# A change to a kernel

A Trainium2 kernel in raw Bass. Each change is traced through the code before it is run; then its result is given, and at the end why.

## The inputs

The reference program's inputs, by name, type and shape:

~~~text
x: float32 [16, 512, 512]
cond_2048: float32 [16, 1024]
mask_BxS_ik0: int32 [16, 512]
mask_BxSx1_fk1: float32 [16, 512, 1]
L0_cond_norm_scale: float32 [512]
L0_cond_norm_bias: float32 [512]
L0_cond_Wq: float32 [512, 512]
L0_cond_bq: float32 [512]
L0_cond_Wk: float32 [512, 512]
L0_cond_bk: float32 [512]
L0_cond_Wv: float32 [512, 512]
L0_cond_bv: float32 [512]
L0_cond_film_emb_W: float32 [1024, 1024]
L0_cond_film_emb_b: float32 [1024]
L0_cond_film_norm_scale: float32 [512]
L0_cond_film_norm_bias: float32 [512]
L0_cond_film_out_W: float32 [512, 512]
L0_cond_film_out_b: float32 [512]
L1_cond_ln_w: float32 [512]
L1_cond_ln_b: float32 [512]
L1_cond_Wq: float32 [512, 512]
L1_cond_bq: float32 [512]
L1_cond_Wk: float32 [512, 512]
L1_cond_bk: float32 [512]
L1_cond_Wv: float32 [512, 512]
L1_cond_bv: float32 [512]
L1_cond_W_emb: float32 [1024, 1024]
L1_cond_b_emb: float32 [1024]
L1_cond_ln2_w: float32 [512]
L1_cond_ln2_b: float32 [512]
L1_cond_W_out: float32 [512, 512]
L1_cond_b_out: float32 [512]
~~~

## The kernel

This version passes the check below. Parts that the changes do not touch are left out, as marked.

~~~python
from contextlib import ExitStack
import concourse.bass as bass
from concourse import mybir
F32, F16, BF16, I32 = mybir.dt.float32, mybir.dt.float16, mybir.dt.bfloat16, mybir.dt.int32
ALU = mybir.AluOpType
ACT = mybir.ActivationFunctionType
AX = mybir.AxisListType
P = 128
B, T, D, E = 16, 512, 512, 1024
NT, NC, NE = T // P, D // P, E // P
HEADS = (16, 8)
EPS = 1e-5
XS = 2048.0
PS = 16384.0
ROOT = 22.63
MASKED = -3.0e38
WK, WQ, WV, WO = range(4)
HI, LO = 0, 1
G, LNB, FS, FB, BK, BE = 0, 4, 8, 12, 16, 20
NV = 28
PRODUCTS = ((HI, HI), (HI, LO), (LO, HI))
PROJ, TR, TAIL = 0, 3, 5
def build(nc, x, cond, mask0, mask1, w, vec, out):
    with ExitStack() as ctx:
        def sb(name, shape, dt):
            return ctx.enter_context(nc.sbuf_tensor(name, shape, dt))
        def sem(name):
            return ctx.enter_context(nc.semaphore(name))
        wsp = [sb(f"wsp{L}", [P, 4, 2, NC, D], F16) for L in range(2)]
# ... lines 30 to 42 left out
        vtmp = sb("vtmp", [P, 2, D], F32)
        z = sb("z", [P, 3, T], F32)
        th = sb("th", [P, 2, T], F32)
        madd = sb("madd", [P, T], F32)
        bc = [sb(f"bc{L}", [P, 3, D], F32) for L in range(2)]
        diag = [sb(f"diag{L}", [P, D], BF16) for L in range(2)]
        ident = sb("ident", [P, P], F32)
        rows = sb("rows", [2 * NV, P], F32)
        cols = sb("cols", [P, 2 * NV], F32)
        embT = sb("embT", [P, NE, B], F32)
        tab = [sb(f"tab{L}", [P, B, 12], F32) for L in range(2)]
        film_t = sb("film_t", [P, 2, NC, B], F32)
        vms = sb("vms", [P, NT], F32)
        ghs = sb("ghs", [P, 8], F32)
        sc = [sb(f"sc{L}", [P, 40], F32) for L in range(2)]
        gs = sb("gs", [P, 4, NC], F32)
        gabs = sb("gabs", [P, NC], F32)
        kam = sb("kam", [P, 2, NC], F32)
        bkp = sb("bkp", [P, 2, NC], F32)
# ... lines 62 to 79 left out
        ps = ctx.enter_context(nc.psum_tensor("ps", [P, 8, 512], F32))
        AM, AR, S, INV = 0, 6, 12, 18
        CK, CQ, CV, CO, EPSY = 24, 25, 26, 27, 28
        TMP = 30
        FILM, VAL = 4, 5
        def raw(m):
            return wsp[1][:, m].rearrange("p a k n -> p (a k n)").bitcast(F32).rearrange("p (k n) -> p k n", k=NC)
        stage = (xr[1][:, :, :], xin[1][:, :, :])
        def wraw(L, m):
            return raw(m) if L == 0 else stage[m % 2]
        def quarter(i):
            return stage[i % 2].rearrange("p t n -> p (t n)").rearrange("p (k n) -> p k n", k=NE)
        s_x, s_rows, s_bc, s_small, s_mask, s_zero = sem("s_x"), sem("s_rows"), sem("s_bc"), sem("s_small"), sem("s_mask"), sem("s_zero")
        s_w0 = [sem(f"s_w0_{m}") for m in range(4)]
        s_stage = [sem("s_stageA"), sem("s_stageB")]
        s_store = [sem(f"s_store{t}") for t in range(NT)]
# ... lines 96 to 101 stand in the diff
        act_xhi, act_kf, act_ke, act_khi, act_qe, act_qhi, act_vhi = (sem(f"act_{n}") for n in ("xhi", "kf", "ke", "khi", "qe", "qhi", "vhi"))
        act_ahi, act_yh, act_z, act_th, act_hhi = (sem(f"act_{n}") for n in ("ahi", "yh", "z", "th", "hhi"))
        dve_xst, dve_xag, dve_xvar, dve_xh, dve_xlo = (sem(f"dve_{n}") for n in ("xst", "xag", "xvar", "xh", "xlo"))
        dve_kmax, dve_ksum, dve_klo, dve_kb, dve_kb1 = (sem(f"dve_{n}") for n in ("kmax", "ksum", "klo", "kb", "kb1"))
        dve_q, dve_qmax, dve_qs, dve_rq, dve_qlo = (sem(f"dve_{n}") for n in ("q", "qmax", "qs", "rq", "qlo"))
        dve_v, dve_vlo, dve_af, dve_alo = (sem(f"dve_{n}") for n in ("v", "vlo", "af", "alo"))
        dve_yst, dve_yag, dve_yvar, dve_ynb = (sem(f"dve_{n}") for n in ("yst", "yag", "yvar", "ynb"))
        dve_h, dve_o = sem("dve_h"), sem("dve_o")
        pool_vm, pool_gh, pool_km, pool_kn, pool_qs, pool_qn, pool_xr, pool_xstd, pool_ystd, pool_madd, pool_hlo = (
            sem(f"pool_{n}") for n in ("vm", "gh", "km", "kn", "qs", "qn", "xr", "xstd", "ystd", "madd", "hlo"))
        def c1(L, j):
            return sc[L][:, j:j + 1]
# ... lines 114 to 119 left out
        def reused(u, n):
            return not (isinstance(u, int) and u < n)
# ... lines 122 to 125 left out
        def _(sp):
            for t in range(NT):
                sp.sem_inc(s_store[t], 16)
            sp.dma_start(xin[0][:, :, :], x_rows[0]).then_inc(s_x, 16)
            for L in range(2):
                r = NV * L
# ... lines 132 to 138 stand in the diff
                    sp.dma_start(vtmp[0:B, 1, :], mask1).then_inc(s_small, 16)
                    sp.dma_start(z[0:B, 0:2, :].rearrange("p a n -> p (a n)"), cond).then_inc(s_small, 16)
                    sp.dma_start(madd[:, :].bitcast(I32), mask0[0:1, :].to_broadcast((P, T))).then_inc(s_mask, 16)
                    for L in range(2):
                        for j, name in enumerate(("bq", "bv", "bo")):
                            sp.dma_start(bc[L][:, j, :], vec[L][name].rearrange("(a n) -> a n", a=1).to_broadcast((P, D))).then_inc(s_bc, 16)
            def load_mask(u, L, b, tests):
                n0 = count(sp, 4 * u)
                n1 = count(sp, tests)
                sp.wait_ge(s_rows, 16 * 12)
                sp.wait_ge(pool_km, n0)
                sp.wait_ge(dve_kb, n1)
                if L == 1:
                    sp.dma_start(madd[:, :], mask1[bass.ds(b, 1), :].to_broadcast((P, T))).then_inc(s_mask, 16)
# ... lines 153 to 161 left out
            def load_stage(j):
                k = j - 2
                if 0 <= k < 4:
                    sp.wait_ge(pe_film, k + 1)
                elif 4 <= k < 8:
                    sp.wait_ge(act_whi, k + 1)
                    sp.wait_ge(dve_wlo, k + 1)
                    if k < 7:
                        sp.wait_ge(pe_bias, k)
                elif k >= 8:
                    sp.wait_ge(pe_film, k - 3)
                if 4 <= j < 8:
                    sp.dma_start(stage[j % 2], w[1][j - 4].rearrange("(k p) n -> p k n", p=P)).then_inc(s_stage[j % 2], 16)
                else:
                    L, q = (0, j) if j < 4 else (1, j - 8)
# ... lines 177 to 182 stand in the diff
                load_stage(j)
            load_mask(2, 1, 0, 2)
            def store(b, u):
                for t in range(NT):
                    n = count(sp, 4 * u + t + 1)
                    sp.wait_ge(s_rows, 16 * 12)
                    sp.wait_ge(dve_o, n)
                    sp.dma_start(out_rows[b][:, t, :], xr[1][:, t, :]).then_inc(s_store[t], 16)
            with sp.Fori(1, B - 1) as i:
# ... lines 192 to 201 left out
        def _(pool):
            def tt(o, a, b, op):
                return nc.gpsimd.tensor_tensor(o, a, b, op)
# ... lines 205 to 222 left out
            def bounds(L, js):
                for j in js:
                    pool.wait_ge(dve_am, 5 * L + j + 1)
                    pool.partition_all_reduce(c1(L, AR + j), c1(L, AM + j), P, bass.bass_isa.ReduceOp.max).then_inc(pool_am, 1)
            def mask_add(u, L):
# ... lines 228 to 230 left out
                if L == 0:
                    pool.tensor_scalar(madd[:, :], madd[:, :].bitcast(I32), 1.0, MASKED, ALU.is_equal, ALU.mult).then_inc(pool_madd, 1)
                else:
                    pool.tensor_scalar(madd[:, :], madd[:, :], 1.0, 1.0e6, ALU.subtract, ALU.mult).then_inc(pool_madd, 1)
            def x_std(u):
                pool.wait_ge(dve_xvar, u + 1)
                tt(xr_std[:, :], xvar[:, :], mhalf[:, :], ALU.pow).then_inc(pool_xstd, 1)
            def prepare(u, L, b):
                x_std(u)
                mask_add(u, L)
            def residual(u, L, b, t):
# ... lines 242 to 250 stand in the diff
                    if c == 0:
                        pool.wait_ge(pool_madd, u + 1)
                    tt(kf[:, c, :], kf[:, c, :], madd[:, :], ALU.add).then_inc(pool_km, 1)
                def key_norm(c):
# ... lines 255 to 258 left out
                    pool.tensor_scalar(kf[:, c, :], kf[:, c, :], rk[:, c:c + 1], PS, ALU.mult, ALU.mult).then_inc(pool_kn, 1)
                def query_shift(t):
                    pool.wait_ge(dve_qmax, 4 * u + t + 1)
                    tt(heads(qf[:, t, :], A[0]), heads(qf[:, t, :], A[0]), per_head(nqmax[:, t], A[0]), ALU.add).then_inc(pool_qs, 1)
                def query_norm(t):
                    pool.wait_ge(dve_rq, 4 * u + t + 1)
                    pool.wait_ge(act_qe, 4 * u + t + 1)
                    tt(heads(qf[:, t, :], A[0]), heads(qf[:, t, :], A[0]), per_head(rq[:, t], A[0]), ALU.mult).then_inc(pool_qn, 1)
                def h_lo(c):
                    pool.wait_ge(act_hhi, 4 * v + c + 1)
                    tt(hT[:, LO, c, :], z[:, c % 3, :], hT[:, HI, c, :], ALU.subtract).then_inc(pool_hlo, 1)
                def y_std(t):
# ... lines 271 to 292 stand in the diff
                    if not late:
                        residual(u, *A, 0)
                        residual(u, *A, 1)
# ... lines 296 to 304 left out
                if A:
                    if N:
                        x_std(u + 1)
                    key_mask(3)
                if Bu:
                    y_std(2)
# ... lines 311 to 318 stand in the diff
                    key_norm(1)
                    query_shift(1)
                    key_norm(2)
# ... lines 322 to 332 left out
                if Bu:
                    h_lo(2)
                    h_lo(3)
# ... lines 336 to 353 stand in the diff
                step(2 * i + 1, (0, i + 1), (1, i - 1), (1, i))
            step(30, (1, 14), (0, 15), None)
            prepare(31, 1, 15)
            step(31, (1, 15), (1, 14), None)
            step(32, None, (1, 15), None)
        @block.scalar
        def _(act):
            def split_weights(L, ms):
                for m in ms:
                    act.wait_ge(dve_scale, 4 * L + m + 1)
                    if L == 1:
                        act.wait_ge(pe_bias, 3)
                        act.wait_ge(dve_wlo, 4)
                    for k in range(NC):
                        last = nc.scalar.activation(wsp[L][:, m, HI, k, :], wraw(L, m)[:, k, :], ACT.Copy, scale=gs[:, m, k:k + 1])
                    last.then_inc(act_whi, 1)
            def prepare(u):
                for j in range(NC):
                    act.wait_ge(pe_xt, 4 * u + j + 1)
# ... lines 373 to 384 stand in the diff
                            act.wait_ge(pe_kt, 4 * u)
                    bias = kbias if A[0] == 0 else bkp[:, 1]
                    nc.scalar.activation(kf[:, c, :], ps[:, PROJ + c % 3, :], ACT.Identity, bias=bias[:, c:c + 1],
                                         scale=c1(A[0], CK)).then_inc(act_kf, 1)
                def key_exp(c):
                    act.wait_ge(dve_kmax, 4 * u + c + 1)
                    nc.scalar.activation(kf[:, c, :], kf[:, c, :], ACT.Exp, bias=nkmax[:, c:c + 1],
                                         accum_out=ksum[:, c:c + 1]).then_inc(act_ke, 1)
                def y_norm(t):
                    act.wait_ge(dve_ynb, 4 * v + t + 1)
                    if t == 0 and reused(u, 2):
                        act.wait_ge(pe_yt, 4 * v)
                    nc.scalar.activation(yh[:, t, :], ps[:, TAIL + (1 + t) % 3, :], ACT.Identity, bias=ynb[:, t:t + 1],
                                         scale=yr_std[:, t:t + 1]).then_inc(act_yh, 1)
# ... lines 399 to 401 left out
                def film_in(c):
# ... lines 403 to 407 left out
                    nc.scalar.activation(z[:, c % 3, :], ps[:, TR + c % 2, :], ACT.Identity, bias=ghs[:, 4 + c:5 + c],
                                         scale=ghs[:, c:c + 1]).then_inc(act_z, 1)
# ... lines 410 to 436 left out
                if Bu:
# ... lines 438 to 440 left out
                    nc.scalar.activation(As[:, HI, :], af[:, :], ACT.Copy).then_inc(act_ahi, 1)
                if A:
                    key_exp(0)
                    keys(1)
                    key_exp(1)
                    keys(2)
                if Bu:
                    y_norm(0)
                if A:
                    key_exp(2)
                    keys(3)
                if Bu:
                    y_norm(1)
# ... lines 454 to 459 stand in the diff
                    query_exp(0)
                    query_exp(1)
                if Bu:
# ... lines 463 to 491 left out
                    h_hi(3)
                if A:
                    v_hi(2)
# ... lines 495 to 515 stand in the diff
                step(2 * i + 1, (0, i + 1), (1, i - 1), (1, i))
            step(30, (1, 14), (0, 15), None)
            prepare(31)
            step(31, (1, 15), (1, 14), None)
            step(32, None, (1, 15), None)
        @block.vector
        def _(dve):
            ts, stt, tt = nc.vector.tensor_scalar, nc.vector.scalar_tensor_tensor, nc.vector.tensor_tensor
            steps = [0]
            def link(ins):
                steps[0] += 1
                ins.then_inc(dve_pro, 1)
                dve.wait_ge(dve_pro, steps[0])
            def power(L, src, j):
                bits = c1(L, TMP).bitcast(I32)
                link(ts(c1(L, TMP), src, 2.0 ** -20, None, ALU.max))
# ... lines 532 to 586 stand in the diff
                link(ins)
                for c in range(NC):
                    ts(tab[L][:, :, 4 + c], film_t[:, 0, c, :], cols[:, c0 + FS + c:c0 + FS + c + 1], 0.5, ALU.mult, ALU.mult)
                    ins = stt(film_t[:, 1, c, :], film_t[:, 0, c, :], cols[:, c0 + FB + c:c0 + FB + c + 1], film_t[:, 1, c, :], ALU.mult, ALU.add)
                link(ins)
                for c in range(NC):
                    ins = ts(tab[L][:, :, 8 + c], film_t[:, 1, c, :], 0.5, None, ALU.mult)
                link(ins)
                a, b = film_t[:, 0, :, :].rearrange("p c b -> p b c"), film_t[:, 1, :, :].rearrange("p c b -> p b c")
                gain, shift = tab[L][:, :, 4:8], tab[L][:, :, 8:12]
                link(stt(a, gain, -1.0, gain, ALU.mult, ALU.max))
                link(stt(b, shift, -1.0, shift, ALU.mult, ALU.max))
                link(ts(film_t[:, 1, :, :], film_t[:, 1, :, :], 2.0, None, ALU.mult))
                link(stt(film_t[:, 0, :, :], film_t[:, 0, :, :], 2.0 * ROOT, film_t[:, 1, :, :], ALU.mult, ALU.add))
                nc.vector.reduce_max(c1(L, AM + FILM), film_t[:, 0, :, :].rearrange("p c b -> p (c b)"), AX.X).then_inc(dve_am, 1)
                dve.wait_ge(pool_am, 5 * L + 5)
                power(L, c1(L, AR + FILM), FILM)
                link(ts(tab[L][:, :, 4:12], tab[L][:, :, 4:12], c1(L, S + FILM), None, ALU.mult))
                tt(c1(L, CO), c1(L, INV + WO), c1(L, INV + FILM), ALU.mult).then_inc(dve_film, 1)
                dve.wait_ge(dve_film, L + 1)
# ... lines 607 to 618 left out
            def x_norm(u, L, t):
                if t == 0:
                    dve.wait_ge(pool_xstd, u + 1)
                    if reused(u, 1):
                        dve.wait_ge(pe_xt, 4 * u)
                ts(xh[:, t, :], xin[L][:, t, :], xmv[:, t, 0:1], xr_std[:, t:t + 1], ALU.subtract, ALU.mult).then_inc(dve_xh, 1)
            def x_lo(u, j):
                dve.wait_ge(act_xhi, 4 * u + j + 1)
                stt(xT[:, LO, j, :], ps[:, TR + j % 2, :], 1.0, xT[:, HI, j, :], ALU.mult, ALU.subtract).then_inc(dve_xlo, 1)
            def all_masked(u, b):
                dve.wait_ge(pool_madd, u + 1)
                nc.vector.reduce_max(nan0[:, 0:1], madd[:, :], AX.X).then_inc(dve_kb1, 1)
                dve.wait_ge(dve_kb1, 2 * b + 1)
# ... lines 632 to 638 stand in the diff
                    if stats:
                        dve.wait_ge(dve_xst, 4 * u + 8)
                    nc.vector.reduce_max(nkmax[:, c:c + 1], kf[:, c, :], AX.X, negate=True).then_inc(dve_kmax, 1)
                def y_stats(t):
                    dve.wait_ge(pe_y, 4 * v + t + 1)
                    nc.vector.bn_stats(ybs[:, t, :], ps[:, TAIL + (1 + t) % 3, :]).then_inc(dve_yst, 1)
# ... lines 645 to 649 left out
                    ts(yvar[:, t:t + 1], ymv[:, t, 1:2], c1(Bu[0], EPSY), None, ALU.add).then_inc(dve_yvar, 1)
# ... lines 651 to 711 left out
                if N:
                    x_stats(u + 1, *N, 2, v)
                    x_stats(u + 1, *N, 3, v)
                if Bu:
                    y_stats(1)
                if A:
                    key_max(2, stats=bool(N))
                if N:
# ... lines 720 to 722 left out
                    y_stats(2)
                if A:
# ... lines 725 to 730 stand in the diff
                    y_stats(3)
                if A:
# ... lines 733 to 766 left out
                    q_lo(1)
                    v_lo(3)
# ... lines 769 to 776 stand in the diff
                    q_lo(2)
                    q_lo(3)
                if Bu:
                    output(1)
                if N:
# ... lines 782 to 785 left out
                if N:
                    if N[0] == 0:
                        all_masked(u + 1, N[1])
                    x_lo(u + 1, 2)
# ... lines 790 to 844 stand in the diff
        def _(pe):
            mm = nc.tensor.matmul
            def prepare(u):
                for j in range(NC):
                    x_transpose(u, j)
            def x_transpose(u, j):
# ... lines 851 to 854 left out
                elif reused(u, 1):
                    pe.wait_ge(dve_qlo, 4 * u - 1 + j)
# ... lines 857 to 864 stand in the diff
                        pe.wait_ge(s_stage[m % 2], 16 * (3 + m // 2))
                    pe.wait_ge(dve_bias, L + 1)
                    W = wraw(L, m)
                    if m == WK:
                        for c in range(NC):
                            for k in range(NC):
                                last = mm(ps[:, TAIL, c:c + 1], W[:, k, P * c:P * c + P], af[:, P * k:P * k + 1],
                                          start=(k == 0), stop=(k == NC - 1))
                    else:
# ... lines 874 to 882 stand in the diff
                        for k in range(NE):
# ... lines 884 to 890 stand in the diff
                    for a, b in PRODUCTS:
                        for k in range(NC):
                            last = mm(ps[:, bank, :], stationary(a, k), moving(b, k), start=(n == 0), stop=(n == 11))
                            n += 1
                    return last
                def keys(c):
                    if c == 0:
                        pe.wait_ge(dve_xlo, 4 * u + 4)
                        pe.wait_ge(dve_wlo, 4 * A[0] + 1)
# ... lines 900 to 904 left out
                    W = wsp[A[0]][:, WK]
                    product(PROJ + c % 3, lambda a, k: W[:, a, k, P * c:P * c + P], lambda b, k: xT[:, b, k, :]).then_inc(pe_k, 1)
                def queries(t):
# ... lines 908 to 913 left out
                    W = wsp[A[0]][:, WQ]
                    product(PROJ + (4 + t) % 3, lambda a, k: xT[:, a, k, P * t:P * t + P], lambda b, k: W[:, b, k, :]).then_inc(pe_q, 1)
                def values(t):
# ... lines 917 to 922 left out
                    W = wsp[A[0]][:, WV]
                    product(PROJ + (8 + t) % 3, lambda a, k: xT[:, a, k, P * t:P * t + P], lambda b, k: W[:, b, k, :]).then_inc(pe_v, 1)
                def attention():
# ... lines 926 to 930 left out
                    for c in range(NC):
                        n = 0
                        for a, b in PRODUCTS:
                            for t in range(NT):
                                last = mm(ps[:, TAIL, P * c:P * c + P], st[:, a, t, P * c:P * c + P], mv[:, b, t, P * c:P * c + P],
# ... lines 936 to 938 left out
                def ys(t):
# ... lines 940 to 947 left out
                    for c in range(NC):
                        for n, (a, b) in enumerate(PRODUCTS):
                            last = mm(ps[:, TAIL + (1 + t) % 3, P * c:P * c + P], qT[:, a, c, P * t:P * t + P], As[:, b, P * c:P * c + P],
                                      start=(n == 0), stop=(n == 2))
                    last.then_inc(pe_y, 1)
                def y_transpose(c):
# ... lines 954 to 960 left out
                    for t in range(NT):
                        last = nc.tensor.transpose(ps[:, TR + c % 2, P * t:P * t + P], yh[:, t, P * c:P * c + P], ident[:, :])
                    last.then_inc(pe_yt, 1)
                def k_transpose(t):
# ... lines 965 to 970 left out
                    for c in range(NC):
                        last = nc.tensor.transpose(ps[:, TR + t % 2, P * c:P * c + P], kf[:, c, P * t:P * t + P], ident[:, :])
                    last.then_inc(pe_kt, 1)
                def q_transpose(c):
# ... lines 975 to 980 left out
                    for t in range(NT):
                        last = nc.tensor.transpose(ps[:, TR + c % 2, P * t:P * t + P], qf[:, t, P * c:P * c + P], ident[:, :])
                    last.then_inc(pe_qt, 1)
                def output(t):
# ... lines 985 to 991 left out
                    W = wsp[Bu[0]][:, WO]
# ... lines 993 to 997 left out
                if A:
                    keys(1)
                if Bu:
                    ys(0)
                if A:
                    keys(2)
                if Bu:
                    ys(1)
                if A:
# ... lines 1007 to 1012 stand in the diff
                    ys(3)
                if A:
# ... lines 1015 to 1024 left out
                if A:
                    values(0)
                    values(1)
                    k_transpose(0)
                    k_transpose(1)
                    values(2)
                    k_transpose(2)
                    k_transpose(3)
# ... lines 1033 to 1040 stand in the diff
                    q_transpose(2)
                    q_transpose(3)
                if Bu:
                    output(1)
                if N:
# ... lines 1046 to 1049 left out
                if N:
                    x_transpose(u + 1, 2)
                    x_transpose(u + 1, 3)
                if Bu:
                    output(3)
# ... lines 1055 to 1081 stand in the diff
                step(2 * i + 1, (0, i + 1), (1, i - 1), (1, i))
            step(30, (1, 14), (0, 15), None)
            prepare(31)
            step(31, (1, 15), (1, 14), None)
            step(32, None, (1, 15), None)
# ... lines 1087 to 1112 left out
~~~

## The check

Each version is built for the chip and then run in the instruction-level simulator with its race detector on. The run must end, and the outputs must be finite and agree with the reference within bounds. A version can fail by a data race, a semaphore race, a deadlock, NaN or inf, wrong values, a read of memory that it has not written, or a refusal by the build. The simulator fills memory that was never written with NaN and refuses most reads of bytes that still belong to an earlier tile.

## Change 1, to the kernel above

~~~diff
--- before.py
+++ after.py
@@ -96,6 +96,7 @@
         pool_const, dve_pro, act_pro, pool_pro, pe_pro = sem("pool_const"), sem("dve_pro"), sem("act_pro"), sem("pool_pro"), sem("pe_pro")
         pe_bias, pe_film, act_whi, dve_wlo, dve_film = sem("pe_bias"), sem("pe_film"), sem("act_whi"), sem("dve_wlo"), sem("dve_film")
         dve_am, pool_am, dve_scale, dve_bias = sem("dve_am"), sem("pool_am"), sem("dve_scale"), sem("dve_bias")
+        dve_keys, dve_emb, dve_fcopy = sem("dve_keys"), sem("dve_emb"), sem("dve_fcopy")
         dve_prep = sem("dve_prep")
         pe_xt, pe_k, pe_q, pe_v, pe_kt, pe_qt = (sem(f"pe_{n}") for n in ("xt", "k", "q", "v", "kt", "qt"))
         pe_at, pe_y, pe_yt, pe_o = (sem(f"pe_{n}") for n in ("at", "y", "yt", "o"))
@@ -132,7 +133,7 @@
                 for name, n in (("g", 4), ("lnb", 4), ("fs", 4), ("fb", 4), ("bk", 4), ("be", 8)):
                     sp.dma_start(rows[r:r + n, :], vec[L][name].rearrange("(r p) -> r p", p=P)).then_inc(s_rows, 16)
                     r += n
-            for m in range(4):
+            for m in (WK, WQ, WV):
                 sp.dma_start(raw(m), w[0][m].rearrange("(k p) n -> p k n", p=P)).then_inc(s_w0[m], 16)
                 if m == 0:
                     sp.dma_start(vtmp[0:B, 0, :].bitcast(I32), mask0).then_inc(s_small, 16)
@@ -177,6 +178,7 @@
                     sp.dma_start(quarter(j), w[L][4].rearrange("(k p) n -> p k n", p=P)[:, :, 256 * q:256 * q + 256]).then_inc(s_stage[j % 2], 16)
             load_stage(0)
             load_stage(1)
+            sp.dma_start(raw(WO), w[0][WO].rearrange("(k p) n -> p k n", p=P)).then_inc(s_w0[WO], 16)
             load_x(1, 0)
             load_mask(1, 0, 1, 1)
             for j in range(2, 12):
@@ -242,9 +244,8 @@
                 if L == 1:
                     pool.wait_ge(s_store[t], 16 * (b + 1))
                 tt(xr[L][:, t, :], xin[L][:, t, :], bc[L][:, 2, :], ALU.add).then_inc(pool_xr, 1)
-            def step(u, A, Bu, N, between=None):
+            def step(u, A, Bu, N, extra={}):
                 late = Bu is not None and A is not None and A[0] == Bu[0]
-                u_is_0 = Bu is None
                 v = u - 1
                 def key_mask(c):
                     pool.wait_ge(act_kf, 4 * u + c + 1)
@@ -271,22 +272,10 @@
                     pool.wait_ge(dve_yvar, 4 * v + t + 1)
                     tt(yr_std[:, t:t + 1], yvar[:, t:t + 1], mhalf[:, 0:1], ALU.pow).then_inc(pool_ystd, 1)
                 if A:
-                    if u_is_0:
-                        pool.wait_ge(dve_prep, 1)
-                        pool.wait_ge(s_bc, 16 * 6)
-                    else:
-                        pool.wait_ge(dve_prep, A[0] + 1)
-                        pool.wait_ge(act_vhi, 4 * u)
-                        pool.wait_ge(dve_vlo, 4 * u)
-                    pool.tensor_copy(vms[:, :], tab[A[0]][:, bass.ds(A[1], 1), 0:4].rearrange("p a c -> p (a c)")).then_inc(pool_vm, 1)
-                if Bu:
-                    pool.wait_ge(dve_film, Bu[0] + 1)
-                    if reused(u, 2):
-                        pool.wait_ge(act_z, 4 * v)
-                    pool.tensor_copy(ghs[:, :], tab[Bu[0]][:, bass.ds(Bu[1], 1), 4:12].rearrange("p a c -> p (a c)")).then_inc(pool_gh, 1)
-                if A:
                     if A[0] == 0:
                         pool.wait_ge(s_x, 16 * (A[1] + 1))
+                    if Bu is None:
+                        pool.wait_ge(s_bc, 16 * 6)
                     if reused(u, 2) and not late:
                         pool.wait_ge(dve_o, 4 * v)
                     key_mask(0)
@@ -311,8 +300,23 @@
                 if A:
                     if not late:
                         residual(u, *A, 3)
+                if "keys" in extra:
+                    extra["keys"]()
                 if Bu:
                     y_std(3)
+                if A:
+                    if Bu is None:
+                        pool.wait_ge(dve_prep, 1)
+                    else:
+                        pool.wait_ge(dve_prep, A[0] + 1)
+                        pool.wait_ge(act_vhi, 4 * u)
+                        pool.wait_ge(dve_vlo, 4 * u)
+                    pool.tensor_copy(vms[:, :], tab[A[0]][:, bass.ds(A[1], 1), 0:4].rearrange("p a c -> p (a c)")).then_inc(pool_vm, 1)
+                if Bu:
+                    pool.wait_ge(dve_film, Bu[0] + 1)
+                    if reused(u, 2):
+                        pool.wait_ge(act_z, 4 * v)
+                    pool.tensor_copy(ghs[:, :], tab[Bu[0]][:, bass.ds(Bu[1], 1), 4:12].rearrange("p a c -> p (a c)")).then_inc(pool_gh, 1)
                 if A:
                     query_shift(0)
                     key_norm(0)
@@ -336,18 +340,18 @@
                 if A:
                     if N:
                         mask_add(u + 1, N[0])
-                    if between:
-                        between()
+                    if "values" in extra:
+                        extra["values"]()
                     if late:
                         pool.wait_ge(dve_o, 4 * u)
                         for t in range(NT):
                             residual(u, *A, t)
             prepare(0, 0, 0)
-            bounds(0, (0, 1, 2))
-            step(0, (0, 0), None, None)
-            bounds(0, (3, 4))
+            bounds(0, (WK, WQ, WV))
+            step(0, (0, 0), None, None, {"keys": lambda: bounds(0, (WO,))})
             prepare(1, 0, 1)
-            step(1, (0, 1), (0, 0), None, between=lambda: bounds(1, (0, 1, 2, 3, 4)))
+            step(1, (0, 1), (0, 0), None, {"keys": lambda: bounds(0, (FILM,)),
+                                           "values": lambda: bounds(1, (WK, WQ, WV, WO, FILM))})
             prepare(2, 1, 0)
             with pool.Fori(1, B - 1) as i:
                 step(2 * i, (1, i - 1), (0, i), (0, i + 1))
@@ -373,12 +377,12 @@
                     if j == 0 and reused(u, 1):
                         act.wait_ge(pe_v, 4 * u)
                     nc.scalar.activation(xT[:, HI, j, :], ps[:, TR + j % 2, :], ACT.Copy).then_inc(act_xhi, 1)
-            def step(u, A, Bu, N, between=None):
+            def step(u, A, Bu, N, extra={}):
                 v = u - 1
                 def keys(c):
                     act.wait_ge(pe_k, 4 * u + c + 1)
                     if c == 0:
-                        act.wait_ge(dve_prep, A[0] + 1)
+                        act.wait_ge(dve_keys, A[0] + 1)
                         if A[0] == 0:
                             act.wait_ge(dve_kb, A[1] + 1)
                         if Bu:
@@ -454,6 +458,8 @@
                     y_norm(2)
                 if A:
                     key_exp(3)
+                if "keys" in extra:
+                    extra["keys"]()
                 if Bu:
                     y_norm(3)
                 if A:
@@ -495,21 +501,20 @@
                     q_hi(0)
                     q_hi(1)
                     v_hi(3)
-                    if between:
-                        between()
+                    if "values" in extra:
+                        extra["values"]()
                     q_hi(2)
                     q_hi(3)
                     if N:
                         prepare(u + 1)
-            act.wait_ge(dve_pro, 2)
+            act.wait_ge(s_small, 48)
             nc.scalar.activation(th[0:B, :, :].rearrange("p a n -> p (a n)"), z[0:B, 0:2, :].rearrange("p a n -> p (a n)"),
-                                 ACT.Tanh).then_inc(act_pro, 1)
+                                 ACT.Tanh, scale=0.5).then_inc(act_pro, 1)
             prepare(0)
-            split_weights(0, (WK, WQ, WV))
-            step(0, (0, 0), None, None)
-            split_weights(0, (WO,))
+            split_weights(0, (WK, WQ))
+            step(0, (0, 0), None, None, {"keys": lambda: split_weights(0, (WV, WO))})
             prepare(1)
-            step(1, (0, 1), (0, 0), None, between=lambda: split_weights(1, (WK, WQ, WV, WO)))
+            step(1, (0, 1), (0, 0), None, {"values": lambda: split_weights(1, (WK, WQ, WV, WO))})
             prepare(2)
             with act.Fori(1, B - 1) as i:
                 step(2 * i, (1, i - 1), (0, i), (0, i + 1))
@@ -532,55 +537,63 @@
                 link(ts(bits, bits, 0x7F800000, None, ALU.bitwise_and))
                 link(ts(c1(L, S + j).bitcast(I32), bits, -1.0, float(268 << 23), ALU.mult, ALU.add))
                 link(ts(c1(L, INV + j).bitcast(I32), bits, float(14 << 23), None, ALU.subtract))
-            def split_weights(L, ms):
-                g = cols[:, NV * L + G:NV * L + G + NC]
-                for m in ms:
-                    if L == 0:
-                        dve.wait_ge(s_w0[m], 16)
-                    else:
-                        dve.wait_ge(s_stage[m % 2], 16 * (3 + m // 2))
-                    link(nc.vector.tensor_reduce(kam[:, 0, :], wraw(L, m), AX.X, ALU.max, apply_absolute_value=True))
-                    if m != WO:
-                        link(tt(kam[:, 0, :], kam[:, 0, :], gabs[:, :], ALU.mult))
-                    nc.vector.reduce_max(c1(L, AM + m), kam[:, 0, :], AX.X).then_inc(dve_am, 1)
-                    dve.wait_ge(pool_am, 5 * L + m + 1)
-                    power(L, c1(L, AR + m), m)
-                    if m != WO:
-                        ins = ts(gs[:, m, :], g, c1(L, S + m), None, ALU.mult)
-                    else:
-                        ins = ts(gs[:, m, :], ident[:, 0:NC], 0.0, c1(L, S + m), ALU.mult, ALU.add)
-                    ins.then_inc(dve_scale, 1)
-                    dve.wait_ge(dve_scale, 4 * L + m + 1)
-                    dve.wait_ge(act_whi, 4 * L + m + 1)
-                    for k in range(NC):
-                        ins = stt(wsp[L][:, m, LO, k, :], wraw(L, m)[:, k, :], gs[:, m, k:k + 1], wsp[L][:, m, HI, k, :],
-                                  ALU.mult, ALU.subtract)
-                    ins.then_inc(dve_wlo, 1)
-                    if m == WK:
-                        dve.wait_ge(pe_bias, 3 * L + 1)
-                        link(tt(bkp[:, L, :], ps[:, TAIL, 0:NC], cols[:, NV * L + BK:NV * L + BK + NC], ALU.add))
-                        link(ts(c1(L, CK), c1(L, INV + WK), 1.0 / XS, None, ALU.mult))
-                    elif m == WQ:
-                        dve.wait_ge(pe_bias, 3 * L + 2)
-                        dve.wait_ge(s_bc, 16 * 6)
-                        link(tt(bc[L][:, 0, :], ps[:, TAIL + 1, :], bc[L][:, 0, :], ALU.add))
-                        link(ts(c1(L, CQ), c1(L, INV + WQ), 1.0 / XS, None, ALU.mult))
-                    elif m == WV:
-                        dve.wait_ge(pe_bias, 3 * L + 3)
-                        link(tt(bc[L][:, 1, :], ps[:, TAIL + 2, :], bc[L][:, 1, :], ALU.add))
-                        link(ts(c1(L, CV), c1(L, INV + WV), 1.0 / XS, None, ALU.mult))
-                        link(nc.vector.tensor_reduce(c1(L, TMP + 1), bc[L][:, 1, :], AX.X, ALU.max, apply_absolute_value=True))
-                        link(stt(c1(L, TMP + 1), c1(L, AR + WV), float(D), c1(L, TMP + 1), ALU.mult, ALU.add))
-                        power(L, c1(L, TMP + 1), VAL)
-                        link(ts(c1(L, TMP + 2), c1(L, S + VAL), PS, None, ALU.mult))
-                        link(tt(c1(L, TMP + 2), c1(L, TMP + 2), c1(L, TMP + 2), ALU.mult))
-                        link(ts(c1(L, EPSY), c1(L, TMP + 2), EPS, None, ALU.mult))
-                        link(ts(tab[L][:, :, 0:NT], tab[L][:, :, 0:NT], c1(L, S + VAL), None, ALU.mult))
-                        nc.vector.tensor_copy(c1(L, TMP + 3), c1(L, EPSY)).then_inc(dve_prep, 1)
+            def weight_bound(L, m):
+                if L == 0:
+                    dve.wait_ge(s_w0[m], 16)
+                else:
+                    dve.wait_ge(s_stage[m % 2], 16 * (3 + m // 2))
+                if m > 0:
+                    dve.wait_ge(dve_am, 5 * L + m)
+                link(nc.vector.tensor_reduce(kam[:, 0, :], wraw(L, m), AX.X, ALU.max, apply_absolute_value=True))
+                if m != WO:
+                    link(tt(kam[:, 0, :], kam[:, 0, :], gabs[:, :], ALU.mult))
+                nc.vector.reduce_max(c1(L, AM + m), kam[:, 0, :], AX.X).then_inc(dve_am, 1)
+            def weight_scale(L, m):
+                dve.wait_ge(pool_am, 5 * L + m + 1)
+                power(L, c1(L, AR + m), m)
+                if L == 1:
+                    dve.wait_ge(act_whi, m + 1)
+                    dve.wait_ge(dve_wlo, m + 1)
+                if m != WO:
+                    ins = ts(gs[:, m, :], cols[:, NV * L + G:NV * L + G + NC], c1(L, S + m), None, ALU.mult)
+                else:
+                    ins = ts(gs[:, m, :], ident[:, 0:NC], 0.0, c1(L, S + m), ALU.mult, ALU.add)
+                ins.then_inc(dve_scale, 1)
+            def weight_lo(L, m):
+                dve.wait_ge(dve_scale, 4 * L + m + 1)
+                dve.wait_ge(act_whi, 4 * L + m + 1)
+                for k in range(NC):
+                    ins = stt(wsp[L][:, m, LO, k, :], wraw(L, m)[:, k, :], gs[:, m, k:k + 1], wsp[L][:, m, HI, k, :],
+                              ALU.mult, ALU.subtract)
+                ins.then_inc(dve_wlo, 1)
+            def key_constants(L):
+                dve.wait_ge(pe_bias, 3 * L + 1)
+                link(tt(bkp[:, L, :], ps[:, TAIL, 0:NC], cols[:, NV * L + BK:NV * L + BK + NC], ALU.add))
+                ts(c1(L, CK), c1(L, INV + WK), 1.0 / XS, None, ALU.mult).then_inc(dve_keys, 1)
+            def query_constants(L):
+                dve.wait_ge(pe_bias, 3 * L + 2)
+                dve.wait_ge(s_bc, 16 * 6)
+                link(tt(bc[L][:, 0, :], ps[:, TAIL + 1, :], bc[L][:, 0, :], ALU.add))
+                link(ts(c1(L, CQ), c1(L, INV + WQ), 1.0 / XS, None, ALU.mult))
+            def value_constants(L):
+                dve.wait_ge(pe_bias, 3 * L + 3)
+                link(tt(bc[L][:, 1, :], ps[:, TAIL + 2, :], bc[L][:, 1, :], ALU.add))
+                link(ts(c1(L, CV), c1(L, INV + WV), 1.0 / XS, None, ALU.mult))
+                link(nc.vector.tensor_reduce(c1(L, TMP + 1), bc[L][:, 1, :], AX.X, ALU.max, apply_absolute_value=True))
+                link(stt(c1(L, TMP + 1), c1(L, AR + WV), float(D), c1(L, TMP + 1), ALU.mult, ALU.add))
+                power(L, c1(L, TMP + 1), VAL)
+                link(ts(c1(L, TMP + 2), c1(L, S + VAL), PS, None, ALU.mult))
+                link(tt(c1(L, TMP + 2), c1(L, TMP + 2), c1(L, TMP + 2), ALU.mult))
+                link(ts(c1(L, EPSY), c1(L, TMP + 2), EPS, None, ALU.mult))
+                link(ts(tab[L][:, :, 0:NT], tab[L][:, :, 0:NT], c1(L, S + VAL), None, ALU.mult))
+                nc.vector.tensor_copy(c1(L, TMP + 3), c1(L, EPSY)).then_inc(dve_prep, 1)
+            def film_copy(L):
+                dve.wait_ge(pe_film, 4 * (L + 1))
+                nc.vector.tensor_copy(film_t[:, :, :, :].rearrange("p a c b -> p (a c b)"), ps[:, TAIL, 0:NE * B]).then_inc(dve_fcopy, 1)
             def film(L):
                 c0 = NV * L
-                dve.wait_ge(pe_film, 4 * (L + 1))
-                f = ps[:, TAIL, 0:NE * B].rearrange("p (c b) -> p c b", c=NE)
+                dve.wait_ge(dve_fcopy, L + 1)
+                f = film_t[:, :, :, :].rearrange("p a c b -> p (a c) b")
                 for c in range(NC):
                     nc.vector.tensor_scalar(film_t[:, 0, c, :], f[:, c, :], cols[:, c0 + BE + c:c0 + BE + c + 1], 1.0, ALU.add, ALU.add)
                     ins = ts(film_t[:, 1, c, :], f[:, NC + c, :], cols[:, c0 + BE + NC + c:c0 + BE + NC + c + 1], None, ALU.add)
@@ -632,7 +645,7 @@
                 ts(nan0[:, 1:2], nan0[:, 0:1], 10.0, 0.0, ALU.mult, ALU.mult).then_inc(dve_kb1, 1)
                 dve.wait_ge(dve_kb1, 2 * b + 2)
                 ts(kbias[:, :], bkp[:, 0, :], nan0[:, 1:2], None, ALU.add).then_inc(dve_kb, 1)
-            def step(u, A, Bu, N, between=None):
+            def step(u, A, Bu, N, extra={}):
                 v = u - 1
                 def key_max(c, stats=False):
                     dve.wait_ge(pool_km, 4 * u + c + 1)
@@ -725,6 +738,8 @@
                     key_max(3)
                 if Bu:
                     y_shift(2)
+                if "keys" in extra:
+                    extra["keys"]()
                 if A:
                     query(0)
                 if Bu:
@@ -769,8 +784,8 @@
                 if N:
                     for t in range(NT):
                         x_norm(u + 1, N[0], t)
-                if between:
-                    between()
+                if "values" in extra:
+                    extra["values"]()
                 if Bu:
                     output(0)
                 if A:
@@ -790,55 +805,94 @@
                     x_lo(u + 1, 3)
                 if Bu:
                     output(3)
-            def prepare(u, L, b):
+            def prepare(u, L, b, meanwhile=None):
                 for t in range(NT):
                     x_stats(u, L, b, t, u - 1)
                 dve.wait_ge(dve_xst, 4 * u + 4)
                 x_mean(u)
+                if meanwhile:
+                    meanwhile()
                 for t in range(NT):
                     x_norm(u, L, t)
+            def x_los(u):
                 for j in range(NC):
                     x_lo(u, j)
-            dve.wait_ge(s_small, 48)
-            link(ts(vtmp[0:B, 0, :], vtmp[0:B, 0, :].bitcast(I32), 1.0, -1.0, ALU.is_equal, ALU.mult))
-            zc, tc = z[0:B, 0:2, :].rearrange("p a n -> p (a n)"), th[0:B, :, :].rearrange("p a n -> p (a n)")
-            link(ts(zc, zc, 0.5, None, ALU.mult))
-            link(ts(vtmp[0:B, 0, :], vtmp[0:B, 0, :], 1.0, None, ALU.add))
-            dve.wait_ge(act_pro, 1)
-            link(stt(zc, tc, 1.0, zc, ALU.add, ALU.mult))
-            dve.wait_ge(pe_pro, 1)
-            link(nc.vector.tensor_copy(cols[:, :], ps[:, TR, 0:2 * NV]))
-            dve.wait_ge(pe_pro, 2)
-            link(nc.vector.tensor_copy(embT[:, :, :], ps[:, TR + 1, 0:NE * B].rearrange("p (k b) -> p k b", k=NE)))
-            for L in range(2):
-                c = (NE + NT * L) * B
-                link(nc.vector.tensor_copy(tab[L][:, :, 0:NT], ps[:, TR + 1, c:c + NT * B].rearrange("p (t b) -> p b t", t=NT)))
             def norm_vectors(L):
                 g, b = (cols[:, NV * L + j:NV * L + j + NC] for j in (G, LNB))
                 link(stt(gabs[:, :], g, -1.0, g, ALU.mult, ALU.max))
                 link(nc.vector.tensor_copy(af[:, :].rearrange("p (k n) -> p k n", k=NC),
                                            b.rearrange("p (k n) -> p k n", n=1).to_broadcast((P, NC, P))))
                 nc.vector.tensor_copy(c1(L, TMP + 4), gabs[:, 0:1]).then_inc(dve_bias, 1)
+            def columns():
+                dve.wait_ge(pe_pro, 1)
+                link(nc.vector.tensor_copy(cols[:, :], ps[:, TR, 0:2 * NV]))
+                norm_vectors(0)
+            def condition():
+                dve.wait_ge(s_small, 48)
+                zc, tc = z[0:B, 0:2, :].rearrange("p a n -> p (a n)"), th[0:B, :, :].rearrange("p a n -> p (a n)")
+                dve.wait_ge(act_pro, 1)
+                link(stt(zc, tc, 1.0, zc, ALU.add, ALU.mult))
+                link(ts(vtmp[0:B, 0, :], vtmp[0:B, 0, :].bitcast(I32), 1.0, -1.0, ALU.is_equal, ALU.mult))
+                ts(vtmp[0:B, 0, :], vtmp[0:B, 0, :], 1.0, None, ALU.add).then_inc(dve_emb, 1)
+            def first_layer():
+                dve.wait_ge(pe_pro, 2)
+                e = ps[:, TAIL + 2, 0:NE * B].rearrange("p (k b) -> p k b", k=NE)
+                link(ts(embT[:, :, :], e, 0.5, None, ALU.mult))
+                for L in range(2):
+                    c = (NE + NT * L) * B
+                    ins = nc.vector.tensor_copy(tab[L][:, :, 0:NT], ps[:, TAIL + 2, c:c + NT * B].rearrange("p (t b) -> p b t", t=NT))
+                    if L == 0:
+                        link(ins)
+                ins.then_inc(dve_emb, 1)
+                dve.wait_ge(dve_emb, 2)
+                query_constants(0)
+                weight_lo(0, WV)
+                value_constants(0)
+                weight_bound(0, WO)
+                weight_scale(0, WO)
+                weight_lo(0, WO)
             def second_layer():
                 norm_vectors(1)
-                split_weights(1, (WK, WQ, WV, WO))
+                for m in (WK, WQ, WV, WO):
+                    weight_bound(1, m)
+                    weight_scale(1, m)
+                    weight_lo(1, m)
+                    if m == WK:
+                        key_constants(1)
+                    elif m == WQ:
+                        query_constants(1)
+                    elif m == WV:
+                        value_constants(1)
+                film_copy(1)
                 film(1)
-            norm_vectors(0)
-            prepare(0, 0, 0)
-            split_weights(0, (WK, WQ, WV))
+            prepare(0, 0, 0, meanwhile=columns)
+            weight_bound(0, WK)
+            x_los(0)
+            weight_scale(0, WK)
+            weight_bound(0, WQ)
+            weight_lo(0, WK)
+            weight_scale(0, WQ)
+            key_constants(0)
+            dve.wait_ge(dve_keys, 1)
             all_masked(0, 0)
-            step(0, (0, 0), None, None)
-            split_weights(0, (WO,))
-            film(0)
+            condition()
+            weight_bound(0, WV)
+            weight_lo(0, WQ)
+            weight_scale(0, WV)
+            step(0, (0, 0), None, None, {"keys": first_layer})
             prepare(1, 0, 1)
+            x_los(1)
+            film_copy(0)
             all_masked(1, 1)
-            step(1, (0, 1), (0, 0), None, between=second_layer)
+            step(1, (0, 1), (0, 0), None, {"keys": lambda: film(0), "values": second_layer})
             prepare(2, 1, 0)
+            x_los(2)
             with dve.Fori(1, B - 1) as i:
                 step(2 * i, (1, i - 1), (0, i), (0, i + 1))
                 step(2 * i + 1, (0, i + 1), (1, i - 1), (1, i))
             step(30, (1, 14), (0, 15), None)
             prepare(31, 1, 15)
+            x_los(31)
             step(31, (1, 15), (1, 14), None)
             step(32, None, (1, 15), None)
         @block.tensor
@@ -857,8 +911,8 @@
                 for t in range(NT):
                     last = nc.tensor.transpose(ps[:, TR + j % 2, P * t:P * t + P], xh[:, t, P * j:P * j + P], ident[:, :])
                 last.then_inc(pe_xt, 1)
-            def bias(L):
-                for m in (WK, WQ, WV):
+            def bias(L, ms):
+                for m in ms:
                     if L == 0:
                         pe.wait_ge(s_w0[m], 16)
                     else:
@@ -874,9 +928,9 @@
                         for k in range(NC):
                             last = mm(ps[:, TAIL + m, :], af[:, P * k:P * k + P], W[:, k, :], start=(k == 0), stop=(k == NC - 1))
                     last.then_inc(pe_bias, 1)
-            def film(L):
-                pe.wait_ge(dve_prep, L + 1)
-                for q in range(4):
+            def film(L, quarters):
+                pe.wait_ge(dve_keys, L + 1)
+                for q in quarters:
                     j = q + 8 * L
                     pe.wait_ge(s_stage[j % 2], 16 * (j // 2 + 1))
                     for c in (2 * q, 2 * q + 1):
@@ -884,7 +938,7 @@
                             last = mm(ps[:, TAIL, B * c:B * c + B], quarter(j)[:, k, P * (c % 2):P * (c % 2) + P], embT[:, k, :],
                                       start=(k == 0), stop=(k == NE - 1))
                     last.then_inc(pe_film, 1)
-            def step(u, A, Bu, N, between=None):
+            def step(u, A, Bu, N, extra={}):
                 v = u - 1
                 def product(bank, stationary, moving):
                     n = 0
@@ -1007,6 +1061,8 @@
                     keys(3)
                 if Bu:
                     ys(2)
+                if "keys" in extra:
+                    extra["keys"]()
                 if A:
                     queries(0)
                 if Bu:
@@ -1033,8 +1089,8 @@
                     values(3)
                     q_transpose(0)
                     q_transpose(1)
-                if between:
-                    between()
+                if "values" in extra:
+                    extra["values"]()
                 if Bu:
                     output(0)
                 if A:
@@ -1055,27 +1111,32 @@
             pe.wait_ge(pool_const, 5)
             pe.wait_ge(s_rows, 16 * 12)
             nc.tensor.transpose(ps[:, TR, 0:2 * NV], rows[:, :], ident[0:2 * NV, 0:2 * NV]).then_inc(pe_pro, 1)
-            pe.wait_ge(dve_pro, 4)
-            for k in range(NE):
-                nc.tensor.transpose(ps[:, TR + 1, B * k:B * k + B], z[0:B, k // 4, P * (k % 4):P * (k % 4) + P], ident[0:B, 0:B])
-            for L in range(2):
-                for t in range(NT):
-                    c = (NE + NT * L + t) * B
-                    last = nc.tensor.transpose(ps[:, TR + 1, c:c + B], vtmp[0:B, L, P * t:P * t + P], ident[0:B, 0:B])
-            last.then_inc(pe_pro, 1)
-            pe.wait_ge(dve_pro, 8)
+            pe.wait_ge(dve_bias, 1)
+            bias(0, (WK,))
             prepare(0)
-            bias(0)
-            step(0, (0, 0), None, None)
-            film(0)
-            prepare(1)
-            pe.wait_ge(dve_film, 1)
+            def conditions():
+                pe.wait_ge(dve_emb, 1)
+                for k in range(NE):
+                    nc.tensor.transpose(ps[:, TAIL + 2, B * k:B * k + B], z[0:B, k // 4, P * (k % 4):P * (k % 4) + P], ident[0:B, 0:B])
+                for L in range(2):
+                    for t in range(NT):
+                        c = (NE + NT * L + t) * B
+                        last = nc.tensor.transpose(ps[:, TAIL + 2, c:c + B], vtmp[0:B, L, P * t:P * t + P], ident[0:B, 0:B])
+                last.then_inc(pe_pro, 1)
+                bias(0, (WQ,))
+                pe.wait_ge(dve_emb, 2)
+                bias(0, (WV,))
+                film(0, (0, 1))
             def second_layer():
                 pe.wait_ge(act_yh, 4)
-                bias(1)
-                film(1)
-                pe.wait_ge(dve_film, 2)
-            step(1, (0, 1), (0, 0), None, between=second_layer)
+                bias(1, (WK, WQ, WV))
+                film(1, range(4))
+                pe.wait_ge(dve_fcopy, 2)
+            step(0, (0, 0), None, None, {"keys": conditions})
+            film(0, (2, 3))
+            prepare(1)
+            pe.wait_ge(dve_fcopy, 1)
+            step(1, (0, 1), (0, 0), None, {"values": second_layer})
             prepare(2)
             with pe.Fori(1, B - 1) as i:
                 step(2 * i, (1, i - 1), (0, i), (0, i + 1))
~~~

### Trace

1. Hunks in order.
- Semaphores `dve_keys`, `dve_emb`, `dve_fcopy` are added.
- SP: the `raw(WO)` load moves behind `load_stage(0)` and `load_stage(1)`.
- Pool: the `vms` and `ghs` copies move from the step start to after `y_std(3)`. `bounds` is regrouped under "keys" and "values".
- ACT: `keys(0)` waits `dve_keys`. Tanh takes `scale=0.5` and waits `s_small`. Weight splits are regrouped.
- DVE: `split_weights` is cut into bound, scale, lo and constants. `film_copy` moves PSUM bank TAIL (5) into `film_t`. The prologue is reordered, and the embedding is read from bank TAIL+2 (7).
- PE: `bias(L, ms)`, `film(L, quarters)`, embedding transposes into bank 7, and waits on `dve_fcopy`.

2. SP order. `load_stage(0)` and `(1)` have k = -2 and -1, so neither waits. The WO load follows them without a wait and increments `s_w0[WO]`. Readers wait `s_w0[m]`, 16. `load_stage(2)` waits `pe_film` 1 and `load_stage(3)` waits 2. PE `film(0, (0, 1))` supplies both inside step 0. `load_x(1, 0)` and `load_mask(1, 0, 1, 1)` come first; the mask waits `pool_km` 4, met in step 0, and `dve_kb` 1, met before step 0, both before "keys" needs a later load. DVE `all_masked(0, 0)` raises `dve_kb`. `stage` is `xr[1]` and `xin[1]`. No cycle here.

3. DVE start. `prepare(0)` runs stats, then `columns` waits `pe_pro` 1. PE transposes rows first, so this is met. `norm_vectors(0)` writes `gabs` and `af` and raises `dve_bias`. PE then does `bias(0, (WK,))` after `s_w0[0]`, writing bank 5 columns 0 to 3 and raising `pe_bias` to 1. PE `prepare(0)` writes banks TR+j%2 = 3, 4. Bank 3 was read by the `cols` copy, which is followed by a link wait and `dve_bias`; PE waited `dve_bias` 1. Is the `dve_bias` increment after the `cols` read? Yes, the link made DVE wait. Closed.

4. `weight_bound(0, WK)`: reduce into `kam`, then `dve_am` 1. Pool `bounds(0, (WK, WQ, WV))` waits `5L+j+1`. `x_los(0)` waits `act_xhi`; ACT runs tanh after `s_small`, then `prepare(0)`. ACT has no DVE dependency there. `weight_scale(0, WK)` waits `pool_am` 1, raises `dve_scale` 1. `weight_bound(0, WQ)` waits `dve_am` 1 so that `kam` is free. `weight_lo(WK)` waits `act_whi` 1. `weight_scale(WQ)` raises `dve_scale` 2. `key_constants` waits `pe_bias` 1, raises `dve_keys` 1. The order of `dve_scale` increments: each later one sits behind linked operations. Between scale(WK) and scale(WQ) is `weight_lo(WK)`, which waits `dve_scale` 1. Closed.

5. `power` scratch `c1(L, TMP)`: each link waits, so successive powers are ordered. In `weight_scale`, the final `ts` reads S+m after its link. Is the `dve_wlo` order safe? WK's lo is followed by linked operations whose semaphore is `dve_pro`, not `dve_wlo`; `weight_lo(WQ)` comes later. `dve_wlo` increments come from one engine, in FIFO order. Before this version the same two increments also came from this one engine in the same order, so no new order is asked of it.

6. `condition()`: waits `act_pro` 1, then writes `z` from `th`. Tanh(0.5·cond) with (t+1)·cond equals 2·silu(cond), and `embT` is multiplied by 0.5. Values agree. Mask row 0: is_equal times -1 gives 0 or -1, then plus 1. Row 1 is float from `mask1`. The last `ts` raises `dve_emb` 1; it is preceded by links on `z`. PE `conditions` waits `dve_emb` 1, covering `z` and both halves of `vtmp` (DVE observed `s_small` 48). Does PE itself see the `s_small` DMA into `vtmp[:,1]`? It sees it transitively through DVE's wait. Closed.

7. Do `z` and `vtmp` collide with step use? `z` is written by `film_in` only when `Bu`, in step 1; `vtmp` is used by DVE's value path in step 0, probably in values after "keys". PE transposes of `vtmp` finish before `pe_pro` 2, on which `first_layer` waits. `first_layer` runs at "keys", before `query(0)`. Closed.

8. `af` and `As`: `norm_vectors(0)` writes `af`; bias WK, WQ, WV read it. In step 0, who rewrites `af`? `dve_af` follows attention, at step 1 for `Bu`. `value_constants(0)` waits `pe_bias` 3 inside step 0. Closed. In step 1 `second_layer` calls `norm_vectors(1)`, overwriting `af` after ACT's `As[HI]` copy and the DVE lo, as before.

9. PSUM banks in step 0. PROJ banks are 0..2; `keys(c)` uses 0,1,2,0. At "keys" PE writes bank 7 (transposes), then `bias(WQ)` writes TAIL+1 = 6, then waits `dve_emb` 2, then `bias(WV)` writes bank 7, then film 0 and 1 write bank 5. Bank 7 reads by DVE: `embT` copy is linked, tab[0] copy is linked, tab[1] copy raises `dve_emb` 2. All complete before PE's `bias(WV)`. DVE itself waits `dve_emb` 2. Bank 5: `key_constants` reads columns 0 to 3; the link precedes `dve_keys` 1, and `film` waits `dve_keys` 1. Closed.

10. Does bank 5 film survive until `film_copy(0)`? PE writes quarters 0, 1 in step 0 and 2, 3 after it. `start=` clears bits for the bank only; each group of eight k matmuls completes before the next, so nothing is lost. With `Bu` None, `attention`, `ys` and `output` need a `Bu`; step 0 writes no TAIL bank. In "keys" on step 0, bank 7 bias WV is read by `value_constants(0)` before step 1. Columns of film span 8·16 = 128. `film(0, (2, 3))` then reads stages 0, 1 for j=2, 3 with `16*(j//2+1)` = 32. Closed.

11. DVE at "keys" on step 0: `first_layer` waits `pe_pro` 2, behind PE's `keys(3)`. `keys(3)` needs bank 0 free through ACT `keys(0)`, whose waits `dve_keys` 1 and `dve_kb` 1 are met before. ACT `keys(0)` also depends on nothing of WV. `query_constants(0)` waits `pe_bias` 2: PE follows. `weight_lo(0, WV)` waits `act_whi` 3; ACT "keys" runs `split_weights(0, (WV, WO))` after `key_exp(3)`, needing `dve_scale` 3. DVE gave it before step 0 by `weight_scale(0, WV)`, which waits `pool_am` 3; Pool gives this before its step 0. `key_exp(3)` needs `key_max(3)`, before DVE "keys". ACT then waits `dve_scale` 4 from `weight_scale(0, WO)`, which waits `pool_am` 4; Pool "keys" `bounds(0, (WO,))` follows `residual(3)` and `key_mask(3)`.

12. Pool residuals in step 0 read `bc[0][:, 2]`, written by the `s_bc` DMA, and `xin[0]`. The new `if Bu is None: s_bc 96` precedes. Is `s_bc` issued by SP before anything blocking? The loads sit in the `m == 0` branch, unwaited. Closed. `mask_add(0)` precedes and feeds `all_masked(0, 0)`.

13. `weight_lo(0, WQ)` before step 0 waits `act_whi` 2: ACT `split_weights(0, (WK, WQ))` after `prepare(0)`. PE `queries(0)` presumably waits `dve_wlo` 2; its wait lines are left out. `raw(WO)` lies in `wsp[1][:, 3]`; layer 1 writes begin in step 1 after `act.wait_ge(dve_wlo, 4)` and `pe_bias` 3. Closed.

14. Step 0 queries and values on DVE: `query(0)` uses `bc[0][:, 0]` and CQ, linked. EPSY and tab scaling precede `dve_prep` 1. Pool's `vms` copy waits `dve_prep` 1, after "keys". `value_constants(0)` does not wait for Pool. Can ordering deadlock? Pool reaches `vms` only after "keys", and DVE needs Pool's `pool_am` 4 only. Then Pool does `query_shift(0)`, waiting `dve_qmax`. Closed.

15. `vms` reuse in steady steps: written after waits `act_vhi` 4u and `dve_vlo` 4u, so readers of step u-1 are past. `dve_vlo` 4u sits after v_lo(3) of step u-1, unaffected by step u. Before this u's values it is waited by `pool_vm`, whose count is unchanged. `ghs`: waits `act_z` 4v for the previous step's `film_in`; ACT's `film_in` waits for `pool_gh` in an elided part. In ACT `film_in(0)` follows y transpose, after "keys". If Pool's `y_std(3)` needs `dve_yvar`, which needs `ys(3)`, PE issues `ys(3)` after `queries(0)`. `ys(3)` bank is TAIL+4%3 = 6, not blocked by `ghs`. Does `queries(0)` need `ghs` or `vms`? Bank (4+0)%3 = 1, freed by ACT `keys(1)`. `ys(3)` reuses bank 6 of `ys(0)` ((1+0)%3 = 1), freed by `y_norm(0)`, needing `y_std(0)`. No dependence on the moved copies.

16. Step 1. Pool "keys" runs `bounds(0, (FILM,))` before `y_std(3)` and waits `dve_am` 5, raised in DVE `film(0)` at DVE "keys". DVE reaches it after `y_shift(2)` and `key_max(3)`; Pool's `key_mask(3)` and `y_std(2)` precede its "keys". `y_shift(2)` would need `pool_ystd` 3, given by `y_std(2)`. Met. Pool then waits `dve_film` 1, raised by DVE `film(0)`. Of other engines' semaphores, `film(0)` waits `pool_am` 5 only. Closed.

17. `film_copy(0)` runs after `x_los(1)`. PE `prepare(1)` comes after `film(0, (2, 3))`, so `pe_film` 4 is raised before. PE then waits `dve_fcopy` 1 before attention writes bank 5. DVE `film(0)` waits `dve_fcopy` 1. `f` aliases `film_t`: `film_t` is [P, 2, NC, B], flattened c = 0..7, so f[c] is film_t[0, c], f[NC+c] is film_t[1, c]. Each op is in place on the same bytes. Closed: element-aligned in-place.

18. CO: `output(1...)` uses `CO` from `film(0)`, `dve_film` 1. DVE in order with `dve.wait_ge(dve_film, L + 1)`. In step 1, A=(0,1) `residual` on Pool does not use it. Closed.

19. Second layer. ACT "values" needs `pe_bias` 3, `dve_wlo` 4, `dve_scale` 5 to 8. DVE: `weight_bound(1, WK)` waits `s_stage[0]` 48, meaning SP `load_stage(4)`: k=2, `pe_film` 3. Fine. In it `m > 0` is false for WK: does `kam` reuse race with the `reduce_max` of layer 0 WO? `weight_scale(0, WO)` waited `pool_am` 4, which follows it. Closed. `weight_scale(1, m)` waits `act_whi` m+1 and `dve_wlo` m+1, protecting `gs`. For L=1 `gs[:, m]` differ by m. Closed.

20. `bias(1)` on PE: WK into bank 5, WQ 6, WV 7. PE waits `act_yh` 4, so ys banks are read by ACT; y_stats read by DVE earlier are transitive through ynb. `film(1)` writes bank 5 after `dve_keys` 2. `key_constants(1)` links before raising 2. `load_stage(8)` waits `pe_film` 5? `elif j-2 ... k>=8` needs `pe_film` k-3 for k = 8, 9: 5 and 6, for j = 10, 11. j = 8, 9 are k = 6, 7, waiting `act_whi` 7, 8, `dve_wlo` 7, 8 and `pe_bias` 6. Quarter waits 16·(8//2+1) = 80: the fifth load on `s_stage[0]` (j=0,2,4,6,8). Closed.

21. `dve_bias` 2 for L=1 is awaited by PE `bias(1)`. `af` rewritten by `norm_vectors(1)`: `gabs` was last read in layer 0 under links. `dve_film` 2: Pool waits it in step 3. PE now waits `dve_fcopy` 2, then `output(1)` uses bank TAIL; DVE's `film(1)` no longer touches PSUM. Closed.

22. `film_t` reuse: `film_copy(1)` overwrites after `film(0)` ended under `dve_film` 1. `film(0)`'s reads were linked. The `ts(...)` in `film` reading `film_t[:,0]` with `tab` are linked by the last. In `film(L)`, the first loop's c = 0..3 unlinked ops write separate slices. Only the last carries the link. The next read of `film_t[:, 0, c]` relies on FIFO completion, as in the printed link pattern.

23. `dve_kb1` inside `all_masked(0,0)`: `dve.wait_ge(dve_keys, 1)` orders CK. `kbias` reads `bkp` after its link. `all_masked(1, 1)` overwrites `kbias`: step 0 ACT reads raised `act_kf` 4, and DVE passed `key_max` on `pool_km` 4, which waited `act_kf` 4. Closed. `bkp[:, 1]` and CK for layer 1 are used from step 2 under `dve_keys` 2. ACT reading `CV`/CQ is by DVE. Does ACT elsewhere rely on `dve_prep` for EPSY? EPSY is read by DVE `yvar` alone.

24. ACT tanh waits `s_small` 48, three DMAs of 16 in all, so only the full count satisfies it. DVE writes `z` after `act_pro` 1. Closed. `pe_pro` and the `dve_pro` waits on ACT and PE were removed together, so the changed link count harms nobody printed.

25. Weighing. No printed line gives a cycle or unordered access. The riskiest new access is the embedding in bank 7 against `bias(0, (WV,))`; it closes with `pe.wait_ge(dve_emb, 2)`. The remaining risk lies in the left-out waits of `query`, `v` and `film_in`. The forecast is a pass.

Verdict before the run: it passes the check (chance of passing: 77 in 100).

### Result

The version passed the check.

## Why change 1 passed

A near version deadlocked:

~~~text
DeadlockException: Deadlock detected!
simulate(): machine quiescent with 53 timeline(s) still parked — deadlock:
  core 0 I-103: parked on SemWait { wait: SyncWait { sync_type: semaphore, id: 123, ant_name: Some("act_whi"), wait_mode: sem_ge_imm, wait_value: Some(5), wait_reg: None }, receive_overhead_ns: 0 }
  core 0 I-1934: parked on SemWait { wait: SyncWait { sync_type: semaphore, id: 127, ant_name: Some("pool_am"), wait_mode: sem_ge_imm, wait_value: Some(5), wait_reg: None }, receive_overhead_ns: 7 }
[cut]
~~~

From that version to this one:

~~~diff
--- before.py
+++ after.py
@@ -301,8 +301,8 @@
                     if not late:
                         residual(u, *A, 3)
-                if Bu:
-                    y_std(3)
                 if "keys" in extra:
                     extra["keys"]()
+                if Bu:
+                    y_std(3)
                 if A:
                     if Bu is None:
~~~

The easiest break is step 1, on Pool and DVE. In DVE's stream `extra["keys"]()` is `film(0)`, which raises `dve_am` to 5 and then waits `pool_am` 5. It is issued before `query(0)` and `y_stats(3)`. Only Pool's `bounds(0, (FILM,))` can raise `pool_am` to 5.

Pool's `y_std(3)` waits `dve_yvar` at 4*0 + 3 + 1 = 4, a variance that DVE can form only after `y_stats(3)`, hence after `film(0)`. In this version Pool's `if "keys" in extra:` stands before `y_std(3)`. Pool therefore answers `dve_am` 5 first, `film(0)` finishes, DVE reaches `y_stats(3)`, and `y_std(3)` is satisfied.

The near version has `y_std(3)` first. Pool then waits for a value behind `film(0)`, while `film(0)` waits for the reduction behind `y_std(3)`. The message shows I-1934 parked on `pool_am` 5, which fits that wait in `film(0)`. I-103 on `act_whi` 5 is likely SP in `load_stage(6)`, a downstream victim, since the second layer's splits come later. Pool's own parked wait falls in the cut part.

The deciding rule comes from the code: each engine's stream issues in order, so a reply must not stand behind a wait that needs the reply.

On a chip. No chip run of this version is shown, and a pass in the simulator leaves that open.

The trace in hindsight. The forecast was right. Step 16 decided it: Pool "runs `bounds(0, (FILM,))` before `y_std(3)`", which is the order the near version reversed. It did not spell out that `y_std(3)` needs `dve_yvar` 4 from behind DVE's `film(0)`.

Step 4 is false in "ACT has no DVE dependency there": `prepare(0)` waits `pe_xt`, whose transposes read `xh`, written by DVE's `x_norm`. Step 10 is false in "step 0 writes no TAIL bank": `conditions` inside step 0 writes banks 7, 6 and 5, as step 9 says. Step 24 is false where it counts `pe_pro` among what was removed: only the `dve_pro` waits on ACT and PE went, while PE still raises `pe_pro` and DVE still waits for it at 1 and 2. Step 23 is false in "EPSY is read by DVE `yvar` alone": the `tensor_copy` that raises `dve_prep` reads it too, also on DVE, so its conclusion about ACT is not harmed.

Steps 13, 15, 16, 21 and 23 leaned on left-out lines. The pass settles for the simulator the doubts about left-out waits in step 25, which ranked bank 7 as riskiest instead of this handshake.

To carry over. When a request-and-reply block such as `film(0)` with `bounds(0, (FILM,))` is inserted into two in-order streams, check that no wait placed before the reply on one engine needs work issued after the request's wait on the other.
